# A change to a kernel

A Trainium2 kernel in raw Bass. Each change is traced through the code before it is run; then its result is given, and at the end why.

## The inputs

From the reference program:

~~~python
kernel_name = 'mk_hybrid_d1_jaxref_r8_677da6'
~~~

The reference program's inputs, by name, type and shape:

~~~text
L0_attn_a_x: float32 [4, 512, 256]
L0_attn_a_wq: float32 [256, 256]
L0_attn_a_wk: float32 [256, 256]
L0_attn_a_wv: float32 [256, 256]
L0_attn_a_wo: float32 [256, 256]
L0_attn_a_fq1_w: float32 [16, 16]
L0_attn_a_fq1_b: float32 [16]
L0_attn_a_fq2_w: float32 [16, 16]
L0_attn_a_fq2_b: float32 [16]
L0_attn_a_fk1_w: float32 [16, 16]
L0_attn_a_fk1_b: float32 [16]
L0_attn_a_fk2_w: float32 [16, 16]
L0_attn_a_fk2_b: float32 [16]
L0_attn_a_norm_w: float32 [16]
L0_attn_b_qkv_w: float32 [768, 256]
L0_attn_b_qkv_b: float32 [768]
L0_attn_b_out_w: float32 [256, 256]
L0_attn_b_out_b: float32 [256]
L0_ffn_gate_w: float32 [8, 256]
L0_ffn_expert_gate: float32 [8, 176, 256]
L0_ffn_expert_up: float32 [8, 176, 256]
L0_ffn_expert_down: float32 [8, 256, 176]
L0_ffn_shared_gate: float32 [352, 256]
L0_ffn_shared_up: float32 [352, 256]
L0_ffn_shared_down: float32 [256, 352]
~~~

## The kernel

This version passes the check below. Parts that the changes do not touch are left out, as marked.

~~~python
from contextlib import ExitStack
import numpy as np
import concourse.bass as bass
from concourse import mybir
ALU = mybir.AluOpType
ACT = mybir.ActivationFunctionType
AX_X = mybir.AxisListType.X
F32 = mybir.dt.float32
F32R = mybir.dt.float32r
BF16 = mybir.dt.bfloat16
U32 = mybir.dt.uint32
P = 128
B, L, D = 4, 512, 256
T = L // P
KD = D // P
H = 16
DK = D // H
EPS = 1e-5
E, I, ISH = 8, 176, 352
LEAD = 32
FP = LEAD + ISH + E * I
FT = FP // P
SHARED = LEAD + ISH
SHARED_TILES = SHARED // P
CH = FP // 2
TS = 5
NEG = -1e30
C_ID, C_TRI, C_BD, C_EVEN, C_ODD, C_IOTA, C_HALF, C_ONE, C_DIAG, C_EMB, C_END = 0, 128, 256, 384, 385, 386, 394, 410, 411, 443, 955
V_Q1, V_Q2, V_K1, V_K2, V_NW, V_BQ, V_BK, V_END = 0, 1, 2, 3, 4, 5, 7, 9
SHIFT = 3 * DK
NT = H // 2
NJ = 6
QUERY_JOBS = (((0, 3, 0),), ((1, 3, 0),), ((0, 2, 0), (0, 0, 384)), ((1, 2, 0), (1, 0, 384)), ((0, 1, 0),), ((1, 1, 0),))
KEY_JOBS = (((0, 0, 0),), ((1, 0, 0),), ((0, 3, 0), (0, 1, 128)), ((1, 3, 0), (1, 1, 128)), ((0, 2, 0),), ((1, 2, 0),))
def slot(y):
    return min(y, 4), (y == 5) * 2 * P, 4 * P if y < 4 else 2 * P
def diagonals(jobs, by_key):
    starts = sorted(c if by_key else c + t * P for _, t, c in jobs)
    return starts[0], len(starts)
# ... lines 40 to 53 left out
RING = ring_jobs()
ORDER = [job for tau in sorted(RING) for job in RING[tau]]
RING_AT = {job: i for i, job in enumerate(ORDER)}
NR = len(RING_AT)
NSTACK = 2 * NT
def ring_read(job):
    def by_scalar(j):
        return j[0] == "stack"
    return by_scalar(job), sum(RING_AT[j] <= RING_AT[job] and by_scalar(j) == by_scalar(job) for j in RING_AT)
def build(nc, x_in, wqk, wv_t, wo_t, fmap, vecs, qkv_t, out_t, rows_b, gu_t, down_t, consts, sel_in, out):
    ctx = ExitStack()
    with ctx:
        def sb(name, shape, dt=F32):
            return ctx.enter_context(nc.sbuf_tensor(name, shape, dt))
        def sem(name):
            return ctx.enter_context(nc.semaphore(name))
# ... lines 70 to 96 left out
        work = sb("work", [P, 5, L])
# ... lines 98 to 117 left out
        def small(slot, n, dt=F32):
            a = kflat[:, slot * T * E:(slot + n) * T * E].bitcast(dt)
            return a.rearrange("p (t e) -> p t e", t=T) if n == 1 else a.rearrange("p (n t e) -> p n t e", n=n, t=T)
# ... lines 121 to 131 left out
        bank = ctx.enter_context(nc.psum_tensor("bank", [P, 8, 512], F32))
# ... lines 133 to 147 left out
        NPC, NPL = len(pieces), len(places)
        FIRST, TURN = 3, 5
        def wide_at(c):
            return x[:, 2 + c % 2, :]
        def v_at(t, h0, h1):
            return vp[:, t, h0 // 2:h1 // 2, 0:4:3, :]
        def staged(i):
            shape = pieces[i][3]
            n = int(np.prod(shape))
            a = places[i % NPL][:, 0:n]
            return a if len(shape) == 1 else a.rearrange("p (a n) -> p a n", a=shape[0])
        l_pc = [sem(f"l_pc{i}") for i in range(NPL)]
        w_hi = sem("w_hi")
        w_lo = sem("w_lo")
        p_bd = sem("p_bd"); p_fold = sem("p_fold"); p_fhi = sem("p_fhi"); p_flo = sem("p_flo"); p_c16 = sem("p_c16")
        s_bn = sem("s_bn"); s_ag = sem("s_ag"); s_ve = sem("s_ve"); s_rs = sem("s_rs")
        s_tok = sem("s_tok")
# ... lines 165 to 175 left out
        s_pj = sem("s_pj")
        s_tmp = sem("s_tmp")
# ... lines 178 to 217 left out
        s_mx = sem("s_mx")
        s_sh = sem("s_sh")
        s_k = sem("s_k")
        s_e = sem("s_e")
        s_pvb = sem("s_pvb")
        s_u = sem("s_u")
        s_rc = sem("s_rc")
        s_out = sem("s_out")
        TURNED = ((4, 6), (0, 1), (0, 1), (0, 1), (0, 1), (4, 6))
        GV = 16
        block = ctx.enter_context(nc.Block())
        @block.sync
        def _(sp):
            sp.dma_start(cst[:, :], consts).then_inc(l_cst, 16)
            sp.dma_start(sel_raw[0], sel_in[:, 0:sel_a]).then_inc(l_cst, 16)
            sp.dma_start(sel_raw[1], sel_in[:, sel_a:sel_n]).then_inc(l_cst, 16)
            sp.dma_start(wqk_raw, wqk.rearrange("w (h p) i -> p w h i", p=P)).then_inc(l_wa, 16)
            sp.dma_start(fm, fmap).then_inc(l_wa, 16)
            sp.dma_start(vec[:, :], vecs).then_inc(l_wa, 16)
            sp.dma_start(rowb[:, :, :], rows_b).then_inc(s_out, 16)
            for i, (src, _, _, _, _) in enumerate(pieces):
                if i == FIRST:
                    sp.wait_ge(p_c16, 5)
                    sp.dma_start(xin[:, :, :], x_in[0].rearrange("(t p) d -> p t d", p=P)).then_inc(l_x, 16)
                if i >= NPL:
                    sp.wait_ge(w_lo, i - NPL + 1)
                sp.dma_start(staged(i), src).then_inc(l_pc[i % NPL], 16)
            for b in range(B):
                sp.wait_ge(s_res, 8 * b + 6)
                sp.dma_start(xin[:, :, :], x_in[min(b + 1, B - 1)].rearrange("(t p) d -> p t d", p=P)).then_inc(l_x, 16)
                if b < B - 1:
                    sp.wait_ge(s_res, 8 * b + 8)
                    sp.dma_start(out[b].rearrange("(t p) d -> p t d", p=P), x[:, :, :]).then_inc(s_out, 16)
            sp.wait_ge(s_res, 8 * B)
            sp.dma_start(out[B - 1].rearrange("(t p) d -> p t d", p=P), x[:, :, :]).then_inc(s_out, 16)
            sp.wait_ge(s_out, 16 * (B + 1))
        def piece_in(eng, i):
            eng.wait_ge(l_pc[i % NPL], 16 * (i // NPL + 1))
        @block.gpsimd
        def _(pool):
            def rsqrt_ln(b, s):
                for h in range(2):
                    tt = slice(2 * h, 2 * h + 2)
                    pool.wait_ge(s_ve, b * 8 + (2 * s + h + 1))
                    nc.gpsimd.tensor_tensor(rstd[:, tt], ve[:, tt], cst[:, C_HALF:C_HALF + 2], ALU.pow).then_inc(s_rs, 1)
            pool.wait_ge(p_bd, 5)
            nc.gpsimd.memset(vp[:, :, :, :, :], 0.0).then_inc(s_one, 1)
            rsqrt_ln(0, 0)
            def fill(dst, value):
                src = iota8[:, value:value + 1].broadcast_to(dst.shape)
                return nc.gpsimd.tensor_tensor(dst, src, src, ALU.mult)
            def beside_v(value):
                to = vp[:, :, :, 1:3, :].rearrange("p t n g e -> p (t n) (g e)")
                src = iota8[:, None, value:value + 1].broadcast_to([P, T * H // 2, 2 * DK])
                nc.gpsimd.tensor_tensor(to, src, src, ALU.mult).then_inc(s_one, 1)
            with pool.Fori(0, B) as b:
                for c in range(T):
                    if c >= 2:
                        pool.wait_ge(s_wd, b * 4 + (c - 1))
                    pool.wait_ge(s_me, b * T + (c + 1))
                    nc.gpsimd.tensor_tensor(sc16[:, c % 2, :], ve[:, :], cst[:, C_HALF:C_HALF + H], ALU.pow).then_inc(s_sc16, 1)
                rsqrt_ln(b, 1)
                pool.wait_ge(s_pv, b * 8 + 8)
                beside_v(1)
                pool.wait_ge(s_op, b * 4 + 1)
                fill(spread, 0).then_inc(s_pool, 1)
                pool.wait_ge(s_dn, b * (2 * FT) + FT)
                fill(kflat[:, 0:L], 0).then_inc(s_pool, 1)
                pool.wait_ge(s_pool, b * 6 + 2)
                for even_odd in range(2):
                    diag = cst[:, C_DIAG + even_odd * DK:C_DIAG + (even_odd + 1) * DK]
                    c = (1 + 4 * even_odd) * DK
                    diag2 = diag[:, None, :].broadcast_to([P, 2, DK])
                    nc.gpsimd.tensor_tensor(spread[:, c:c + 2 * DK].rearrange("p (g d) -> p g d", g=2), diag2, diag2,
                                            ALU.mult).then_inc(s_pool, 1)
                    c = (9 + 2 + 4 * even_odd) * DK
                    nc.gpsimd.tensor_tensor(spread[:, c:c + DK], diag, diag, ALU.mult).then_inc(s_pool, 1)
                rsqrt_ln(b, 2)
                pool.wait_ge(s_tok, b * (4 * TS) + 12)
                for t in range(T):
                    i = nc.gpsimd.tensor_tensor(x[:, t, :], x[:, t, :], rowb[:, 1, :], ALU.add)
                i.then_inc(s_xb, 1)
                pool.wait_ge(s_pvb, b * (NT * NJ) + NT * NJ)
                beside_v(0)
                rsqrt_ln(b, 3)
                rsqrt_ln(b, 4)
        @block.scalar
        def _(act):
            def split_hi(b, i):
                for k in range(KD):
                    act.wait_ge(s_tr, b * (2 * TS) + (2 * i + k + 1))
                    nc.scalar.copy(xt[:, 0, k, :], bank[:, TURNED[i][k], :]).then_inc(s_hi, 1)
            def high_part(i):
                _, hi, _, _, factor = pieces[i]
                piece_in(act, i)
                if factor is None:
                    nc.scalar.copy(hi, staged(i)).then_inc(w_hi, 1)
                else:
                    nc.scalar.activation(hi, staged(i), ACT.Copy, scale=vec[:, factor:factor + 1]).then_inc(w_hi, 1)
            act.wait_ge(l_wa, 48)
            for i in range(FIRST):
                high_part(i)
            for w in range(4):
                act.wait_ge(p_fold, w + 1)
                nc.scalar.copy(w_feat[:, 0, w, :, :], bank[:, w, :].rearrange("p (k n) -> p k n", k=KD)).then_inc(p_fhi, 1)
            for i in range(FIRST, TURN):
                high_part(i)
            split_hi(0, 0)
            for i in range(TURN, NPC):
                high_part(i)
            with act.Fori(0, B) as b:
                def split_qk_hi(n, half, is_q):
                    act.wait_ge(s_qk, b * 8 + n)
                    if not is_q:
                        nc.scalar.copy(ks[:, 0, half, :], qk[:, half, :]).then_inc(s_sph, 1)
                    else:
                        for odd in range(2):
                            nc.scalar.activation(qs[:, 0, half, odd, :], qk[:, 2 + half, :], ACT.Copy,
                                                 scale=cst[:, C_EVEN + odd:C_EVEN + odd + 1]).then_inc(s_sph, 1)
                def widen(c):
                    act.wait_ge(s_sc16, b * 4 + (c + 1))
                    if c == 0:
                        act.wait_ge(s_out, b * 16 + 16)
                    if c >= 2:
                        act.wait_ge(s_bc, b * 4 + (c - 1))
                    nc.scalar.copy(wide_at(c).rearrange("p (h d) -> p h d", d=DK),
                                   sc16[:, c % 2, :, None].broadcast_to([P, H, DK])).then_inc(s_wd, 1)
                def high_out(c):
                    act.wait_ge(s_on, b * 4 + (c + 1))
                    cols = slice(c * P, (c + 1) * P)
                    nc.scalar.copy(xt[:, 0, :, cols], on[:, :, cols]).then_inc(s_onh, 1)
                for j in range(4):
                    act.wait_ge(s_pj, b * 4 + (j + 1))
                    if j >= 2:
                        act.wait_ge(s_qk, b * 8 + (j - 1))
                    nc.scalar.activation(work[:, j % 2, :], bank[:, (2 * j + 2) % 8, :], ACT.Identity,
                                         bias=vec[:, (V_K1, V_K1, V_Q1, V_Q1)[j]:(V_K1, V_K1, V_Q1, V_Q1)[j] + 1]
                                         ).then_inc(s_tmp, 1)
                    if j >= 1:
                        split_qk_hi(j, (j - 1) % 2, j - 1 >= 2)
                split_qk_hi(4, 1, True)
                for t in range(T):
                    act.wait_ge(s_vp, b * 4 + (t // 2 + 1))
                    nc.scalar.copy(v_at(t, 0, H), bank[:, 2 + t // 2, (t % 2) * D:(t % 2 + 1) * D].rearrange(
                        "p (n a e) -> p n a e", a=2, e=DK)).then_inc(s_vs, 1)
                for i in range(2):
                    act.wait_ge(s_kt, b * 2 + (i + 1))
                    nc.scalar.copy(ktok[:, :, i * P:(i + 1) * P], bank[:, 4 + i, :].rearrange("p (t n) -> p t n", t=T)
                                   ).then_inc(s_ktok, 1)
                for c in range(T):
                    act.wait_ge(s_oc, b * 4 + (c + 1))
                    if c:
                        act.wait_ge(s_qm, b * T + c)
                    nc.scalar.activation(sq.rearrange("p (k l) -> p k l", k=KD), on[:, :, c * P:(c + 1) * P], ACT.Square).then_inc(s_sq, 1)
                    if c >= 1:
                        widen(c - 1)
                    if c >= 2:
                        high_out(c - 2)
                widen(T - 1)
                high_out(T - 2)
                high_out(T - 1)
                def ffn(f):
                    split_hi(b, 1 if f == 0 else 4)
                    def high(i):
                        act.wait_ge(s_h, b * (2 * FT) + (f * FT + i + 1))
                        if i >= 3:
                            act.wait_ge(s_dn, b * (2 * FT) + (f * FT + i - 2))
                        nc.scalar.copy(hs[:, 2 * (i % 3), :], work[:, 3 + i % 2, :]).then_inc(s_hh, 1)
                    for i in range(FT):
                        act.wait_ge(s_up, b * (2 * FT) + (f * FT + i + 1))
                        if i == 0:
                            nc.scalar.copy(logits, bank[:, 4, :]).then_inc(s_lc, 1)
                        nc.scalar.activation(work[:, i % 2, :], bank[:, 4 + i % 2, :], ACT.Silu).then_inc(s_sg, 1)
                        if i >= 1:
                            high(i - 1)
                        if i == 1:
                            act.wait_ge(s_gv, b * (2 * GV) + (f * GV + 2))
                            nc.scalar.activation(gb[:, :, :], ga[:, :, :], ACT.Exp).then_inc(s_ge, 1)
                    high(FT - 1)
                    if f == 1:
                        split_hi(b, 5)
                ffn(0)
                split_hi(b, 2)
                def half_high(half):
                    for op in range(2):
                        act.wait_ge(s_qk, b * 8 + (4 + 2 * half + op + 1))
                        nc.scalar.copy(ks[:, 0, op, :], qk[:, 2 * op + half, :]).then_inc(s_bh, 1)
                def stack_out(tau, op):
                    k = RING_AT["stack", tau, op]
                    act.wait_ge(s_x, b * NR + (k + 1))
                    if op == 0:
                        nc.scalar.activation(stack[:, tau % 3, 0, :], bank[:, k % 3, :], ACT.Identity,
                                             bias=cst[:, C_ONE:C_ONE + 1]).then_inc(s_xa, 1)
                    else:
                        nc.scalar.copy(stack[:, tau % 3, 1, :], bank[:, k % 3, :]).then_inc(s_xa, 1)
                def exponentials(tau, y):
                    act.wait_ge(s_k, b * (NT * NJ) + (tau * NJ + y + 1))
                    if tau:
                        act.wait_ge(s_pvb, b * (NT * NJ) + ((tau - 1) * NJ + y + 1))
                    at, c, n = slot(y)
                    nc.scalar.activation(probs[:, at, c:c + n], bank[:, 3 + (tau * NJ + y) % 4, 0:n], ACT.Exp,
                                         scale=DK ** -0.5).then_inc(s_e, 1)
                def raw_out(r):
                    act.wait_ge(s_pvb, b * (NT * NJ) + (2 * r + 2) * NJ)
                    if r >= 2:
                        act.wait_ge(s_tok, b * (4 * TS) + (12 + r - 1))
                    nc.scalar.copy(raw[:, r % 2, :], bank[:, 7, :]).then_inc(s_u, 1)
                half_high(0)
                for tau in range(-3, NT):
                    if tau >= 0:
                        for y in (4, 5):
                            exponentials(tau, y)
                    if tau + 3 < NT:
                        for op in range(2):
                            stack_out(tau + 3, op)
                    if tau == 0:
                        half_high(1)
                    if 0 <= tau + 1 < NT:
                        for y in range(4):
                            exponentials(tau + 1, y)
                    if tau >= 0 and tau % 2 == 1 and tau < NT - 1:
# ... lines 439 to 443 left out
        def _(dve):
            dve.wait_ge(l_cst, 48)
            nc.vector.tensor_copy(ident16[:, :], ident).then_inc(p_c16, 1)
            nc.vector.tensor_scalar(neg16[:, :], tri, 1.0, -NEG, ALU.subtract, ALU.mult).then_inc(p_c16, 1)
            nc.vector.tensor_copy(sel16[:, 0:sel_a], sel_raw[0]).then_inc(p_c16, 1)
            nc.vector.tensor_copy(sel16[:, sel_a:sel_n], sel_raw[1]).then_inc(p_c16, 1)
            nc.vector.memset(c16[:, :, 3 * E:32], 0.0).then_inc(p_c16, 1)
            dve.wait_ge(l_wa, 48)
            for w in range(4):
# ... lines 453 to 458 left out
            def carry(semaphore, value):
                dve.wait_ge(semaphore, value)
                nc.vector.tensor_copy(spare[:, carried[0]:carried[0] + 1], cst[:, C_ODD:C_ODD + 1])
                carried[0] += 1
            def statistics(b, s, h, src):
                tiles = (2 * h, 2 * h + 1)
                for t in tiles:
                    nc.vector.bn_stats(st6[:, t, :], src[:, t, :]).then_inc(s_bn, 1)
                if isinstance(b, int):
                    dve.wait_ge(s_bn, 2 * h + 2)
                else:
                    carry(s_bn, b * 16 + (4 * s + 2 * h + 2))
                for t in tiles:
                    nc.vector.bn_aggr(mv[:, t, :], st6[:, t, :]).then_inc(s_ag, 1)
                dve.wait_ge(s_ag, b * 16 + (4 * s + 2 * h + 2))
                nc.vector.tensor_scalar(ve[:, 2 * h:2 * h + 2], mv[:, 2 * h:2 * h + 2, 1], EPS, None, ALU.add).then_inc(s_ve, 1)
            def normalized(b, s, src):
                for t in range(T):
                    if t % 2 == 0:
                        dve.wait_ge(s_rs, b * 8 + (2 * s + t // 2 + 1))
                    nc.vector.tensor_scalar(xn[:, t, :], src[:, t, :], mv[:, t, 0:1], rstd[:, t:t + 1],
                                            ALU.subtract, ALU.mult).then_inc(s_tok, 1)
            def split_lo(b, i):
                for k in range(KD):
                    dve.wait_ge(s_hi, b * (2 * TS) + (2 * i + k + 1))
                    nc.vector.tensor_tensor(xt[:, 1, k, :], bank[:, TURNED[i][k], :], xt[:, 0, k, :].bitcast(F32),
                                            ALU.subtract).then_inc(s_lo, 1)
            def low_part(i):
                _, hi, lo, _, factor = pieces[i]
                dve.wait_ge(w_hi, i + 1)
                if factor is None:
                    nc.vector.tensor_tensor(lo, staged(i), hi.bitcast(F32), ALU.subtract).then_inc(w_lo, 1)
                else:
                    nc.vector.scalar_tensor_tensor(lo, staged(i), vec[:, factor:factor + 1], hi.bitcast(F32),
                                                   ALU.mult, ALU.subtract).then_inc(w_lo, 1)
            for i in range(FIRST):
                low_part(i)
# ... lines 496 to 505 left out
            split_lo(0, 0)
            for i in range(TURN, NPC):
                low_part(i)
            dve.wait_ge(w_lo, NPC)
            dve.wait_ge(p_c16, 5)
            dve.wait_ge(s_one, 1)
            with dve.Fori(0, B) as b:
                carried[0] = 0
                def split_qk_lo(n, half, is_q):
                    dve.wait_ge(s_sph, b * 6 + n)
                    if not is_q:
                        nc.vector.tensor_tensor(ks[:, 1, half, :], qk[:, half, :], ks[:, 0, half, :].bitcast(F32),
                                                ALU.subtract).then_inc(s_spl, 1)
                    else:
                        for odd in range(2):
                            nc.vector.scalar_tensor_tensor(qs[:, 1, half, odd, :], qk[:, 2 + half, :],
                                                           cst[:, C_EVEN + odd:C_EVEN + odd + 1],
                                                           qs[:, 0, half, odd, :].bitcast(F32),
                                                           ALU.mult, ALU.subtract).then_inc(s_spl, 1)
                def outputs_raw(c):
                    dve.wait_ge(s_pv, b * 8 + 2 * (c + 1))
                    nc.vector.tensor_copy(on[:, :, c * P:(c + 1) * P],
                                          bank[:, 4 + c % 2, 0:D].rearrange("p (k l) -> p k l", k=KD)).then_inc(s_oc, 1)
                def scaled(c):
                    dve.wait_ge(s_bc, b * 4 + (c + 1))
                    dve.wait_ge(s_oc, b * 4 + (c + 1))
                    nc.vector.tensor_tensor(on[:, :, c * P:(c + 1) * P], on[:, :, c * P:(c + 1) * P],
                                            bank[:, 6 + c % 2, D:2 * D].rearrange("p (k l) -> p k l", k=KD), ALU.mult
                                            ).then_inc(s_on, 1)
                def low_out(c):
                    dve.wait_ge(s_onh, b * 4 + (c + 1))
                    cols = slice(c * P, (c + 1) * P)
                    nc.vector.tensor_tensor(xt[:, 1, :, cols], on[:, :, cols], xt[:, 0, :, cols].bitcast(F32),
                                            ALU.subtract).then_inc(s_onl, 1)
# ... lines 540 to 560 left out
                def scores_out(m):
                    dve.wait_ge(s_sc, b * 8 + (m + 1))
                    if m >= 2:
                        dve.wait_ge(s_pv, b * 8 + (m - 1))
                    for i in range(2):
                        nc.vector.tensor_tensor(work[:, 2 * (m % 2) + i, :].rearrange("p (h c) -> p h c", h=4),
                                                bank[:, 2 * (m % 2) + i, :].rearrange("p (h c) -> p h c", h=4),
                                                tri[:, None, :].broadcast_to([P, 4, P]), ALU.mult).then_inc(s_st, 1)
                def states_out():
                    for i, (lo, hi) in enumerate(((0, 2), (2, 3))):
                        dve.wait_ge(s_kv, b * 2 + (i + 1))
                        n = 2 * (hi - lo)
                        nc.vector.tensor_tensor(kvm[:, lo:hi, :].rearrange("p a (h n) -> p (a h) n", n=P),
                                                bank[:, 6 + i, 0:n * P].rearrange("p (a n) -> p a n", n=P),
                                                bdmask[:, None, :].broadcast_to([P, n, P]), ALU.mult).then_inc(s_kvm, 1)
                def mean_squares(c):
                    dve.wait_ge(s_qm, b * T + (c + 1))
                    if c:
                        dve.wait_ge(s_sc16, b * 4 + c)
                    nc.vector.tensor_scalar(ve[:, :], bank[:, 6 + c % 2, 0:H], 1.0 / DK, EPS, ALU.mult, ALU.add
                                            ).then_inc(s_me, 1)
# ... lines 582 to 599 left out
                def last_chunk():
                    scaled(3)
                    low_out(3)
# ... lines 603 to 607 left out
                    def step(ins, wait=True):
                        g[0] += 1
                        ins.then_inc(s_gv, 1)
                        if wait:
                            dve.wait_ge(s_gv, b * (2 * GV) + g[0])
                    def wide(a):
                        return a.broadcast_to([P, T, E])
# ... lines 615 to 649 left out
                    def n(i):
                        return b * (2 * FT) + (f * FT + i + 1)
                    def low(i):
                        dve.wait_ge(s_hh, n(i))
                        nc.vector.tensor_tensor(hs[:, 2 * (i % 3) + 1, :], work[:, 3 + i % 2, :],
                                                hs[:, 2 * (i % 3), :].bitcast(F32), ALU.subtract).then_inc(s_hl, 1)
# ... lines 656 to 682 left out
                    if f == 1:
                        split_lo(b, 5)
                def products_done(f):
                    return [(s_dh, b * 2 + (f + 1)), (s_dn, b * (2 * FT) + (f + 1) * FT)]
                ffn(0)
                residual(1, 0, x, products_done(0), 2)
                split_lo(b, 2)
                def half_low(half):
                    for op in range(2):
                        dve.wait_ge(s_bh, b * 4 + (2 * half + op + 1))
                        nc.vector.tensor_tensor(ks[:, 1, op, :], qk[:, 2 * op + half, :],
                                                ks[:, 0, op, :].bitcast(F32), ALU.subtract).then_inc(s_bl, 1)
                def qk_out(half):
                    for op in range(2):
                        n = 2 * half + op
                        dve.wait_ge(s_bp, b * 4 + (n + 1))
                        c = (V_BK, V_BQ)[op] + half
                        nc.vector.scalar_tensor_tensor(qk[:, 2 * op + half, :], bank[:, 2 + n, :], vec[:, c:c + 1],
                                                       emb, ALU.add, ALU.mult).then_inc(s_qk, 1)
                def v_out(i):
                    dve.wait_ge(s_vp, b * 4 + (2 + i + 1))
                    for t in (2 * i, 2 * i + 1):
                        nc.vector.tensor_tensor(v_at(t, 0, H), bank[:, 6 + i, (t % 2) * D:(t % 2 + 1) * D].rearrange(
                            "p (n a e) -> p n a e", a=2, e=DK), rowb[:, 0, :].rearrange("p (n a e) -> p n a e", a=2, e=DK),
                                                ALU.add).then_inc(s_vs, 1)
                qk_out(0)
                half_low(0)
                v_out(0)
                def shift_out(tau, src):
                    nc.vector.tensor_tensor(stack[:, tau % 3, 1, :], stack[:, tau % 3, 1, :].bitcast(F32), src,
                                            ALU.add).then_inc(s_xf, 1)
                def maxima(tau, n, src):
                    if n == 0 and tau:
                        dve.wait_ge(s_sh, b * (2 * NT) + 2 * tau)
                    if n < 2:
                        nc.vector.tensor_reduce(mx[:, n, 3:4], src, AX_X, ALU.max).then_inc(s_xf, 1)
                    elif n < 4:
                        nc.vector.tensor_reduce(mx[:, n - 2, 2:3], src[:, 0:3 * P], AX_X, ALU.max).then_inc(s_mx, 1)
                        nc.vector.tensor_reduce(mx[:, n - 2, 0:1], src[:, 3 * P:4 * P], AX_X, ALU.max).then_inc(s_xf, 1)
                    else:
                        nc.vector.tensor_reduce(mx[:, n - 4, 1:2], src[:, 0:2 * P], AX_X, ALU.max).then_inc(s_xf, 1)
                    if n == NJ - 1:
                        dve.wait_ge(s_xf, b * (NR - NSTACK) + ring_read(("scores", tau, n))[1])
                        dve.wait_ge(s_mx, b * (2 * NT) + 2 * (tau + 1))
                        at = shifts.rearrange("p t (a c) -> p a t c", a=2)
                        nc.vector.tensor_scalar(at[:, :, :, SHIFT].bitcast(F32R), mx[:, :, :], -1.0, None, ALU.mult
                                                ).then_inc(s_sh, 1)
                        dve.wait_ge(s_sh, b * (2 * NT) + (2 * tau + 1))
                        nc.vector.scalar_tensor_tensor(at[:, :, :, SHIFT + 1].bitcast(F32R), mx[:, :, :], -1.0,
                                                       at[:, :, :, SHIFT], ALU.mult, ALU.subtract).then_inc(s_sh, 1)
                def outputs_out(r, src):
                    pairs = src.rearrange("p (t n g e) -> p t n g e", t=T, n=2, e=DK)
                    inv = ve[:, :].rearrange("p (t n a) -> p t n a", t=T, n=2)
                    if r:
                        dve.wait_ge(s_xf, b * (NR - NSTACK) + ring_read(("outputs", r - 1))[1])
                        dve.wait_ge(s_tok, b * (4 * TS) + (12 + r))
                    for a in range(2):
                        ins = nc.vector.reciprocal(inv[:, :, :, a], pairs[:, :, :, 1 + a, 0])
                        ins.then_inc(s_rc, 1)
                    dve.wait_ge(s_rc, b * NT + 2 * (r + 1))
                    to = xn[:, :, 4 * DK * r:4 * DK * (r + 1)].rearrange("p t (n a e) -> p t n a e", a=2, e=DK)
                    for a in range(2):
                        ins = nc.vector.tensor_tensor(to[:, :, :, a, :], pairs[:, :, :, 3 * a, :],
                                                      inv[:, :, :, a, None].broadcast_to([P, T, 2, DK]), ALU.mult)
                        ins.then_inc((s_tok, s_xf)[a], 1)
                for tau in range(-3, NT + 1):
                    for job in RING[tau]:
                        if job[0] == "stack":
                            continue
                        k = RING_AT[job]
                        src = bank[:, k % 3, :]
                        dve.wait_ge(s_x, b * NR + (k + 1))
                        if job[0] == "shift":
                            shift_out(job[1], src)
                        elif job[0] == "scores":
                            maxima(job[1], job[2], src)
                        else:
                            outputs_out(job[1], src)
                    if tau == -3:
                        v_out(1)
                    if tau == -2:
                        qk_out(1)
                    if tau == 0:
                        half_low(1)
                split_lo(b, 3)
                dve.wait_ge(s_xb, b + 1)
                residual(2, 2, x, [(s_op, b * 4 + 3), (s_op, b * 4 + 4)], 3)
                ffn(1)
                residual(3, 0, x, products_done(1))
        @block.tensor
        def _(pe):
            pe.wait_ge(l_cst, 48)
            for w in range(4):
                pe.wait_ge(p_bd, w + 1)
                for k in range(KD):
                    for half in range(KD):
                        ins = nc.tensor.matmul(bank[:, w, (2 * k + half) * P:(2 * k + half + 1) * P],
                                               wqk_raw[:, w // 2, half, k * P:(k + 1) * P], bd[:, w, :],
                                               start=True, stop=True)
                ins.then_inc(p_fold, 1)
            def transposed(b, i):
                for t in range(T):
                    pe.wait_ge(s_tok, b * (4 * TS) + (4 * i + t + 1))
                    for k in range(KD):
                        ins = nc.tensor.matmul(bank[:, TURNED[i][k], t * P:(t + 1) * P], xn[:, t, k * P:(k + 1) * P], ident,
                                               start=True, stop=True, is_transpose=True)
                        if t == T - 1:
                            ins.then_inc(s_tr, 1)
            transposed(0, 0)
            pe.wait_ge(p_flo, 4)
            pe.wait_ge(w_lo, NPC)
            pe.wait_ge(p_c16, 5)
            with pe.Fori(0, B) as b:
                PASSES = ((0, 0), (1, 0), (0, 1))
                def ready(i):
                    pe.wait_ge(s_lo, b * (2 * TS) + (2 * i + 2))
                def by_feature(dst, weight, i=None):
                    for n, (k, (a, c)) in enumerate((k, ac) for k in range(KD) for ac in PASSES):
                        if i is not None and n % 3 == 0:
                            pe.wait_ge(s_hi, b * (2 * TS) + (2 * i + k + 1))
                        if i is not None and n % 3 == 2:
                            pe.wait_ge(s_lo, b * (2 * TS) + (2 * i + k + 1))
                        ins = nc.tensor.matmul(dst, weight(a, k), xt[:, c, k, :], start=(n == 0), stop=(n == 3 * KD - 1))
                    return ins
                def by_token(dst, t, weight, first):
                    for n, (k, (a, c)) in enumerate((k, ac) for k in range(KD) for ac in PASSES):
                        ins = nc.tensor.matmul(dst, xt[:, a, k, t * P:(t + 1) * P], weight(c, k),
                                               start=(first and n == 0), stop=(n == 3 * KD - 1), skip_group_check=True)
                    return ins
                def two_banks(first, weight, done, before=lambda t: None):
                    for t in range(T):
                        before(t)
                        ins = by_token(bank[:, first + t // 2, (t % 2) * D:(t % 2 + 1) * D], t, weight, t % 2 == 0)
                        if t % 2:
                            ins.then_inc(done, 1)
                for j in range(4):
                    half, pair = j % 2, (2, 2, 0, 0)[j]
                    if j == 3:
                        pe.wait_ge(s_res, b * 8)
                    for i in range(2):
                        ins = by_feature(bank[:, (2 * j + 2 + i) % 8, :],
                                         lambda a, k: w_feat[:, a, pair + i, k, half * P:(half + 1) * P],
                                         0 if (i, j) == (0, 0) else None)
                    ins.then_inc(s_pj, 1)
                pe.wait_ge(s_qk, b * 8 + 1)
                two_banks(2, lambda c, k: w_v[:, c, k, :], s_vp)
                for half in range(KD):
                    pe.wait_ge(s_qk, b * 8 + 2)
                    for t in range(T):
                        ins = nc.tensor.matmul(bank[:, 4 + half, t * P:(t + 1) * P], qk[:, half, t * P:(t + 1) * P],
                                               ident, start=True, stop=True, is_transpose=True)
                    ins.then_inc(s_kt, 1)
                def scores(m):
                    c = m // 2
                    if m >= 2:
                        pe.wait_ge(s_st, b * 16 + 2 * (m - 1))
                    cols = slice(c * P, (c + 1) * P)
                    for half in range(KD):
                        for n, (a, q) in enumerate(PASSES):
                            for i in range(2):
                                rows = slice(32 * (2 * (m % 2) + i), 32 * (2 * (m % 2) + i) + 32)
                                ins = nc.tensor.matmul(bank[:, 2 * (m % 2) + i, half * 2 * P:(half + 1) * 2 * P],
                                                       ks[rows, a, half, cols], qs[rows, q, half, :, cols],
                                                       start=(n == 0), stop=(n == 2))
                    ins.then_inc(s_sc, 1)
                def states():
                    pe.wait_ge(s_ktok, b * 2 + 2)
                    pe.wait_ge(s_vs, b * (2 * T) + T)
                    for n in range(1, T):
                        for half in range(KD):
                            cols = slice(half * P, (half + 1) * P)
                            at = ((n - 1) % 2) * D + half * P
                            for c in range(n):
                                ins = nc.tensor.matmul(bank[:, 6 + (n - 1) // 2, at:at + P], ktok[:, c, cols],
                                                       v_at(c, 8 * half, 8 * half + 8), start=(c == 0), stop=(c == n - 1))
                        if n >= 2:
                            ins.then_inc(s_kv, 1)
                def products(m):
                    c, o = m // 2, 4 + m // 2 % 2
                    if m % 2 == 0:
                        if c == 1:
                            pe.wait_ge(s_kvm, b * 2 + 2)
                        if c >= 2:
                            pe.wait_ge(s_oc, b * 4 + (c - 1))
                        if c:
                            for half in range(KD):
                                cols = slice(half * P, (half + 1) * P)
                                nc.tensor.matmul(bank[:, o, cols], kvm[:, c - 1, cols], qk[:, 2 + half, c * P:(c + 1) * P],
                                                 start=(half == 0), stop=False, skip_group_check=True)
                    pe.wait_ge(s_st, b * 16 + 2 * (m + 1))
                    for hp in range(4):
                        half, odd = hp // 2, hp % 2
                        for i in range(2):
                            r = 2 * (m % 2) + i
                            ins = nc.tensor.matmul(bank[32 * r:32 * r + 32, o, half * P:(half + 1) * P],
                                                   vp[:, c, half * 4 + r, 2 * odd:2 * odd + 2, :],
                                                   work[:, r, hp * P:(hp + 1) * P],
                                                   start=(c == 0 and odd == 0), stop=(odd == 1), skip_group_check=True,
                                                   tile_position=(0, 32 * r))
                    ins.then_inc(s_pv, 1)
                def squares_summed(c):
                    pe.wait_ge(s_sq, b * T + (c + 1))
                    if c >= 2:
                        pe.wait_ge(s_on, b * 4 + (c - 1))
                    for half in range(KD):
                        ins = nc.tensor.matmul(bank[:, 6 + c % 2, half * 8:half * 8 + 8], sq[:, half * P:(half + 1) * P],
                                               bdmask[:, 0:P:DK], start=(half == 0), stop=True, skip_group_check=True)
                    ins.then_inc(s_qm, 1)
                def scales_turned(c):
                    pe.wait_ge(s_wd, b * 4 + (c + 1))
                    if c >= 2:
                        pe.wait_ge(s_on, b * 4 + (c - 1))
                    for half in range(KD):
                        ins = nc.tensor.matmul(bank[:, 6 + c % 2, D + half * P:D + (half + 1) * P],
                                               wide_at(c)[:, half * P:(half + 1) * P], ident,
                                               start=True, stop=True, is_transpose=True)
                    ins.then_inc(s_bc, 1)
                pe.wait_ge(s_qk, b * 8 + 4)
                pe.wait_ge(s_one, b * 2 + 1)
                states()
                pe.wait_ge(s_spl, b * 6 + 6)
                scores(0)
                scores(1)
                for m in range(8):
                    products(m)
                    if m + 2 < 8:
                        scores(m + 2)
                    if m >= 2 and m % 2 == 0:
                        squares_summed(m // 2 - 1)
                    if m >= 4 and m % 2 == 0:
                        scales_turned(m // 2 - 2)
                squares_summed(3)
                scales_turned(2)
                def before_output(t):
                    if t == 3:
                        scales_turned(3)
                    pe.wait_ge(s_onl, b * 4 + (t + 1))
                two_banks(2, lambda c, k: w_o[:, c, k, :], s_op, before_output)
                def ffn(f):
                    i0 = 1 if f == 0 else 4
                    transposed(b, i0)
                    def n(i):
                        return b * (2 * FT) + (f * FT + i + 1)
                    def up(i):
                        cols = slice(i * P, (i + 1) * P)
                        if i >= 2:
                            pe.wait_ge(s_h, n(i - 2))
                        for g in range(2):
                            ins = by_feature(bank[:, 4 + 2 * g + i % 2, :], lambda a, k: w_gu[:, a, g, k, cols],
                                             i0 if (i, g) == (0, 0) else None)
                        if i == SHARED_TILES:
                            pe.wait_ge(s_c16, b * 2 + (f + 1))
                            for t in range(T):
                                ins = nc.tensor.matmul(bank[0:32, 2, t * 64:(t + 1) * 64].bitcast(BF16), c16[:, t, :],
                                                       ident16[:, :], start=True, stop=True, is_transpose=True)
                            ins.then_inc(s_ctp, 1)
                            pe.wait_ge(s_ct, b * 2 + (f + 1))
                        if i >= SHARED_TILES:
                            ins = nc.tensor.matmul(bank[:, 2 + i % 2, :], sel16[:, i * P - SHARED:(i + 1) * P - SHARED], ct16, start=True, stop=True)
                        ins.then_inc(s_up, 1)
                    def down(i):
                        pe.wait_ge(s_hl, n(i))
                        s = 2 * (i % 3)
                        for t in range(T):
                            for a, c in PASSES:
                                ins = nc.tensor.matmul(bank[:, t // 2, (t % 2) * D:(t % 2 + 1) * D],
                                                       hs[:, s + a, t * P:(t + 1) * P], w_dn[:, c, i, :],
                                                       start=(i == 0 and t % 2 == 0 and a == 0 and c == 0),
                                                       stop=(i == FT - 1), skip_group_check=True)
                            if i == FT - 1 and t == 1:
                                ins.then_inc(s_dh, 1)
                        ins.then_inc(s_dn, 1)
                    for i in range(FT + 2):
                        if i < FT:
                            up(i)
                        if i == 1:
                            pe.wait_ge(s_lc, b * 2 + (f + 1))
                            for t in range(T):
                                ins = nc.tensor.matmul(bank[:, 2, t * P:(t + 1) * P], logits[:, t * P:(t + 1) * P],
                                                       ident, start=True, stop=True, is_transpose=True)
                            ins.then_inc(s_lg, 1)
                        if f == 1 and i == FT - 1:
                            pe.wait_ge(s_h, n(FT - 2))
                            transposed(b, 5)
                        if i >= 2:
                            down(i - 2)
                ffn(0)
                transposed(b, 2)
                def qk_projected(half):
                    for op in range(2):
                        cols = slice(((2, 0)[op] + half) * P, ((2, 0)[op] + half + 1) * P)
                        ins = by_feature(bank[:, 2 + 2 * half + op, :], lambda a, k: w_qkv[:, a, k, cols],
                                         2 if half == op == 0 else None)
                        ins.then_inc(s_bp, 1)
                def v_projected(i):
                    for t in (2 * i, 2 * i + 1):
                        ins = by_token(bank[:, 6 + i, (t % 2) * D:(t % 2 + 1) * D], t,
                                       lambda c, k: w_qkv[:, c, k, 2 * D:3 * D], t % 2 == 0)
                    ins.then_inc(s_vp, 1)
                def masks(o, blocks, by_key):
                    c, n = blocks
                    nc.tensor.matmul(bank[:, o, c:c + n * P].rearrange("p (n c) -> p n c", n=n),
                                     (ident16 if by_key else neg16)[:, :],
                                     (neg16 if by_key else ident16)[:, None, :].broadcast_to([P, n, P]), start=True,
                                     stop=False, skip_group_check=True)
                def wait_read(job):
                    by_scalar, count = ring_read(job)
                    if by_scalar:
                        pe.wait_ge(s_xa, b * NSTACK + count)
                    else:
                        pe.wait_ge(s_xf, b * (NR - NSTACK) + count)
                def ring(job):
                    k = RING_AT[job]
                    if k >= 3:
                        wait_read(ORDER[k - 3])
                    return k % 3
                def turned_shifts(tau):
                    o = ring(("shift", tau))
                    pe.wait_ge(s_sh, b * (2 * NT) + 2 * (tau + 1))
                    for t in range(T):
                        ins = nc.tensor.matmul(bank[:, o, t * P:(t + 1) * P], shifts[:, t, :], ident,
                                               start=True, stop=True, is_transpose=True)
                    ins.then_inc(s_x, 1)
                def scores_by_query(tau, n):
                    o = [ring(("scores", tau, n + a)) for a in range(2)]
                    if n == 0:
                        wait_read(("stack", tau, 1))
                    for a in range(2):
                        masks(o[a], diagonals(QUERY_JOBS[n + a], False), False)
                    for i in range(len(QUERY_JOBS[n])):
                        for a in range(2):
                            _, qt, c = QUERY_JOBS[n + a][i]
                            rows = slice(64 * a, 64 * a + 64)
                            ins = nc.tensor.matmul(bank[:, o[a], c:c + (qt + 1) * P],
                                                   stack[rows, tau % 3, 1, qt * P:(qt + 1) * P],
                                                   stack[rows, tau % 3, 0, 0:(qt + 1) * P], start=False, stop=True,
                                                   skip_group_check=True)
                            if i == len(QUERY_JOBS[n]) - 1:
                                ins.then_inc(s_x, 1)
                def stacked(tau, op):
                    o = ring(("stack", tau, op))
                    pe.wait_ge(s_bl, b * 4 + (2 * (tau // 4) + op + 1))
                    if tau == 0 and op == 0:
                        pe.wait_ge(s_pool, b * 6 + 6)
                    rows = slice(32 * (tau % 4), 32 * (tau % 4) + 32)
                    high, low = ((1, 9), (0, 11))[op]
                    nc.tensor.matmul(bank[:, o, :], spread[rows, high * DK:high * DK + P], ks[rows, 0, op, :],
                                     start=True, stop=False)
                    nc.tensor.matmul(bank[:, o, :], spread[rows, low * DK:low * DK + P], ks[rows, 1, op, :],
                                     start=False, stop=True).then_inc(s_x, 1)
                def turned_outputs(r):
                    o = ring(("outputs", r))
                    pe.wait_ge(s_u, b * 4 + (r + 1))
                    for t in range(T):
                        ins = nc.tensor.matmul(bank[:, o, t * P:(t + 1) * P], raw[:, r % 2, t * P:(t + 1) * P], ident,
                                               start=True, stop=True, is_transpose=True)
                    ins.then_inc(s_x, 1)
# ... lines 1040 to 1078 left out
                def first(tau):
                    scores_by_key(tau, 4)
                    products_b(tau, 0)
                PIECES = (first, lambda tau: products_b(tau, 2))
# ... lines 1083 to 1120 left out
def _layout(n):
    def tiled(a):
        return np.tile(a, P // DK)
# ... lines 1124 to 1135 left out
    return {
# ... lines 1137 to 1140 left out
        "fmap": np.stack([np.tile(m.T, (P // DK, 1)) for m in maps], axis=1),
# ... lines 1142 to 1150 left out
def _constants():
# ... lines 1152 to 1167 left out
    c[:, C_EMB:C_EMB + L] = np.tile(emb.T, (P // DK, 1))
    return c
def _selector():
    s = np.zeros((32, FP - SHARED), np.float32)
    for j in range(E * I):
        s[j // I:3 * E:E, j] = 1.0
    return s
def kernel(**inputs):
# ... lines 1176 to 1179 left out
    for name, a in _layout(inputs).items():
        a = np.ascontiguousarray(a)
        arrays[f"in_{name}"] = a
        args.append(nc.dram_tensor(f"in_{name}", a.shape, mybir.dt.from_np(a.dtype), kind="ExternalInput").ap())
    args.append(nc.dram_tensor("out_0", (B, L, D), F32, kind="ExternalOutput").ap())
# ... lines 1185 to 1188 left out
~~~

## The check

Each version is built for the chip and then run in the instruction-level simulator with its race detector on. The run must end, and the outputs must be finite and agree with the reference within bounds. A version can fail by a data race, a semaphore race, a deadlock, NaN or inf, wrong values, a read of memory that it has not written, or a refusal by the build. The simulator fills memory that was never written with NaN and refuses most reads of bytes that still belong to an earlier tile.

## Change 1, to the kernel above

~~~diff
--- before.py
+++ after.py
@@ -325,6 +325,7 @@
             split_hi(0, 0)
             for i in range(TURN, NPC):
                 high_part(i)
+            act.wait_ge(w_lo, NPC)
             with act.Fori(0, B) as b:
                 def split_qk_hi(n, half, is_q):
                     act.wait_ge(s_qk, b * 8 + n)
@@ -790,8 +791,6 @@
                             ins.then_inc(s_tr, 1)
             transposed(0, 0)
             pe.wait_ge(p_flo, 4)
-            pe.wait_ge(w_lo, NPC)
-            pe.wait_ge(p_c16, 5)
             with pe.Fori(0, B) as b:
                 PASSES = ((0, 0), (1, 0), (0, 1))
                 def ready(i):
@@ -825,6 +824,7 @@
                                          0 if (i, j) == (0, 0) else None)
                     ins.then_inc(s_pj, 1)
                 pe.wait_ge(s_qk, b * 8 + 1)
+                pe.wait_ge(w_lo, 2)
                 two_banks(2, lambda c, k: w_v[:, c, k, :], s_vp)
                 for half in range(KD):
                     pe.wait_ge(s_qk, b * 8 + 2)
@@ -921,6 +921,8 @@
                 def ffn(f):
                     i0 = 1 if f == 0 else 4
                     transposed(b, i0)
+                    pe.wait_ge(w_lo, NPC)
+                    pe.wait_ge(p_c16, 5)
                     def n(i):
                         return b * (2 * FT) + (f * FT + i + 1)
                     def up(i):
~~~

### Trace

1. The diff, in order.
   - ACT gains `act.wait_ge(w_lo, NPC)` just before its `Fori`. It touches semaphore `w_lo`.
   - PE loses `pe.wait_ge(w_lo, NPC)` and `pe.wait_ge(p_c16, 5)` before its `Fori`; `p_flo >= 4` stays.
   - PE gains `pe.wait_ge(w_lo, 2)` before the projection that reads `w_v`, banks 2 and 3.
   - PE gains both removed waits in `ffn(f)`, after `transposed(b, i0)`, so twice per trip.

2. ACT's wait: can it deadlock? `w_lo` is raised by DVE in `low_part(i)`, after `w_hi >= i + 1`. ACT issues every `high_part`, pieces 0 to NPC-1, and `split_hi(0, 0)` before the new wait. DVE's `split_lo(0, 0)` needs `s_hi` 1 and 2, both from that split. SP needs `w_lo >= i - NPL + 1` before refilling a place, and earlier low parts supply it. No producer of `w_lo` needs an ACT loop instruction, so the wait ends at NPC.

3. PE's early start, b = 0. The projections j = 0..3 write banks (2,3), (4,5), (6,7), (0,1). Are these still being read?
   - Banks 0 to 3 hold the fold results. ACT copies them and raises `p_fhi`; the low halves are counted by `p_flo`, whose DVE lines are not printed. `p_flo >= 4` remains ahead of the loop.
   - Banks 4 and 6 hold `TURNED[0]`, read by ACT (`s_hi`) and DVE (`s_lo`). The first `by_feature`, on bank 2, waits `s_hi` 1, `s_lo` 1, `s_hi` 2 and `s_lo` 2. Bank 4 is first overwritten at j = 1, after `s_lo >= 2`, and `split_lo` itself follows the ACT copies. Bank 6 comes later still.
   - At j = 3 `s_res >= 0` holds at once, and banks 0, 1 are already free through `p_flo`.

   The operands are `w_feat` (`p_fhi`, `p_flo`) and `xt`, which those same waits cover. The remaining large-weight pieces are not read here.

4. Who relied on PE having seen NPC? `s_pj` used to imply that every staged piece was consumed. ACT's first loop write is `work[:, j % 2, :]` after `s_pj >= 1`. The definition of `places` is not printed, so staging may lie in `work`. DVE could then still be reading `staged(NPC-1)` when ACT writes. The new ACT wait places all ACT loop writes after the last low part, and each low part follows its load. This closes the question whichever buffers `places` names. DVE keeps its own `w_lo >= NPC` before its loop. Pool's first loop write, `sc16`, waits `s_me >= 1` from DVE's loop. SP's loop DMA waits `s_res >= 6`, which also follows DVE loop work. PE writes only PSUM.

5. Is `w_lo >= 2` enough for `w_v`? The piece order is not printed, so the number alone does not decide. The preceding wait is `s_qk >= b * 8 + 1`, at b = 0 value 1. Every printed `s_qk` increment is DVE's inside its loop; the first-phase increment is in an unprinted stretch, indexed by b in its consumers. The `qk` tile cannot be made before `s_tmp`, which follows ACT's loop entry. ACT's loop entry now follows `w_lo >= NPC`. So `s_qk >= 1` carries NPC by ACT as well as by DVE, and the 2 is redundant.

6. `w_o` has no `w_lo` wait of its own right before its projection. Its reader waits `s_onl >= b * 4 + t + 1`, raised by DVE in `low_out` after DVE passed `w_lo >= NPC`. For t = 0 at b = 0 the chain is complete. `w_gu` and `w_dn` sit behind the new ffn wait, and `w_qkv` comes after `ffn(0)`.

7. `ident16`, `sel16`, `c16`: the first PE reads are in `up(SHARED_TILES)`, i = 3, behind `p_c16 >= 5` in `ffn`. Masks, which read `neg16`, come after `ffn(0)`. Between the old and new places PE reads `ident`, covered by `l_cst >= 48`, not the bf16 copies.

8. Semaphore form: printed increments of `w_lo` and `p_c16` are all on DVE, and nothing printed clears either. On trips 1, 2 and 3 the in-loop waits with fixed constants are already satisfied. `transposed(b, i0)` before the moved waits uses `xn`, `ident` and banks 0,1 for f = 0 or 0,1 for f = 1 (`TURNED[4]`), under the unchanged `s_tok`. No added instruction has an operand besides a semaphore.

9. Could PE run ahead over trips? At b = 1, j = 0 still waits `s_hi` 11 and `s_lo` 11, and j = 3 waits `s_res >= 8`. Removal of one-time waits changes nothing there; `s_pj` cannot pass 4 before `s_qk >= 1`.

10. Weighing: no fault was met. The riskiest new overlap is PE's first projections beside the last weight pieces, with ACT's writes to `work` behind them. `act.wait_ge(w_lo, NPC)` closes the latter, and `p_flo` and `s_lo` close the PSUM side. The forecast is a pass, with small doubt from the unprinted placement of pieces.

Verdict before the run: it passes the check (chance of passing: 94 in 100).

### Result

The version passed the check.

## Why change 1 passed

A near version failed with a data race:

~~~text
RaceCondition: Single-core race (core 0)
WRITE(work) without proper synchronization with prior op READ(work) which is DVE instruction #47, but this WRITE is only synchronized with DVE instructions through #44.
Prior Instruction I-1023 : DVE TensorTensor wait:S[w_hi]>=17 out=[dt.float32r@w_dn_set+5888:[[7168, 128], [1, 768]]] in=[dt.float32@work_set:[[2560, 128], [1, 768]], dt.float32@w_dn_set+2304:[[7168, 128], [1, 768]]] op=AluOpType.subtract  update:S[w_lo]++1
[cut]
~~~

From that version to this one:

~~~diff
--- before.py
+++ after.py
@@ -326,4 +326,5 @@
             for i in range(TURN, NPC):
                 high_part(i)
+            act.wait_ge(w_lo, NPC)
             with act.Fori(0, B) as b:
                 def split_qk_hi(n, half, is_q):
~~~

The place most easily broken is `work`. PE used to pass `pe.wait_ge(w_lo, NPC)` before its loop, so ACT's `s_pj` wait implied that DVE had finished with every staged piece. With PE's wait moved later, `s_pj` no longer implies it.

The line that restores the order is `act.wait_ge(w_lo, NPC)` before ACT's `Fori`. The near version differs only by lacking it.

Its message names a DVE subtract that waits for `w_hi>=17`, so `low_part(16)`. That subtract reads 768 elements from the start of a `work` row, so staging does lie in `work`. The writer is cut off. It is likely ACT's `nc.scalar.activation(work[:, j % 2, :], ...)` at j = 0, which writes elements 0 to 511 of that row. The message says the write was ordered only through DVE #44, short of #47. Likely that partial order came from SP's refill wait `w_lo >= i - NPL + 1`, seen through ACT's piece loads.

The rule comes from the message: a write must be synchronized with the earlier read of the same bytes. The Trainium skill agrees that engines run independently and meet only through semaphores. In the kernel before the change, PE's removed wait gave this protection through `s_pj`. DVE's own `dve.wait_ge(w_lo, NPC)` still covers later weight readers. No chip run was made.

The trace in hindsight. The forecast was right. Step 4 decided it: it saw that `s_pj` "used to imply that every staged piece was consumed" and asked whether staging may lie in `work`, with ACT's first loop write as the danger. The near version's message settles that open doubt: `work` is the staging memory for that piece.

Step 3 rested partly on the left-out DVE lines that raise `p_flo`. Step 4 met the left-out definition of `places` and argued for either case. Step 5 rested on the unprinted piece order and the unprinted first `s_qk` increment; it used the ACT and DVE waits for NPC instead of the value 2. The pass agrees with both, but does not show the piece order.

To carry over. When a one-time wait moves later on one engine, list the engines that received its order through that engine's semaphores, and check that each first write into reused staging memory still follows the last read of it.
